# A change to a kernel

A Trainium2 kernel in raw Bass. Each change is traced through the code before it is run; then its result is given, and at the end why.

## The inputs

From the reference program:

~~~python
kernel_name = 'mk_flamingo_gated_d1_seqx_r4_ee61b5'
~~~

The reference program's inputs, by name, type and shape:

~~~text
x: float32 [4, 512, 256]
ctx_1024: float32 [4, 512, 256]
g_xattn: float32 [1]
g_ffn: float32 [1]
L0_xattn_W_proj: float32 [256, 256]
L0_xattn_b_proj: float32 [256]
L0_ffn_Wg: float32 [8, 256]
L0_ffn_W1: float32 [8, 512, 256]
L0_ffn_W2: float32 [8, 512, 256]
L0_ffn_W3: float32 [8, 256, 512]
~~~

## The kernel

This version passes the check below. Parts that the changes do not touch are left out, as marked.

~~~python
from contextlib import ExitStack
import numpy as np
import concourse.bass as bass
from concourse import mybir
F32 = mybir.dt.float32
BF16 = mybir.dt.bfloat16
F16 = mybir.dt.float16
U32 = mybir.dt.uint32
I32 = mybir.dt.int32
ALU = mybir.AluOpType
ACT = mybir.ActivationFunctionType
AX = mybir.AxisListType
P = 128
B, T, D = 4, 512, 256
H, HD, WINDOW = 16, 16, 64
E, FI, TOPK = 8, 512, 2
NTOK = B * T
TPB = T // P
NT = NTOK // P
DB, FB = D // P, FI // P
EPS = 1e-5
Q_SCALE = 1.0 / HD ** 0.5
QUAD = 32
BAND = QUAD + 2 * WINDOW
PARTS = 6 * HD
ROWS = PARTS + 3
GROUP = 4
NG = H // GROUP
SLOTS_OF = (((0, 1, 2), (3, 5), (4,)), ((2, 3, 4), (1, 5), (0,)))
NEG = -1e30
REGION = NTOK + P
NTILES = NTOK * TOPK // P + E - 1
SPARE = E - 1
ROW = D + 2
CHUNK = DB * FI
NCHUNKS = 3 * E
STAGES = (0, 1, 2, 0, 1, 2, 0, 1, 3, 4, 5, 6, 2, 0, 1, 3)
def stage_of(i):
    n = i - E
    before = [m for m in range(n) if STAGES[m] == STAGES[n]]
    return STAGES[n], len(before) + 1, before[-1] + E if before else (E - 1 if STAGES[n] == 2 else None)
X_SCALE = 2.0 ** 11
SPLIT_ORDER = ([(0, e) for e in range(E)] + [(w, e) for w in (1, 2) for e in range(E // 2)] +
               [(w, e) for w in (1, 2) for e in range(E // 2, E)])
C_ID, C_MS, C_MT = 0, P, P + 3 * BAND
C_UP = C_MT + 2 * P
C_ONE = C_UP + P
NCB = C_ONE + P
C_IOTA, C_REG = NCB, NCB + E
C_TILE = C_REG + E
C_DEST = C_TILE + NTILES
C_P = C_DEST + NT
NCF = C_P + 1
SHEADS = [(0, 3), (3, 3), (6, 3), (9, 3), (12, 2), (14, 2)]
NS = len(SHEADS)
P_BUFS = 3
def constants():
    c = np.zeros((P, NCF), np.float32)
    p = np.arange(P)
    c[:, C_ID:C_ID + P] = np.eye(P)
    for kind in range(3):
        ms = c[:, C_MS + kind * BAND:C_MS + (kind + 1) * BAND]
        col = np.arange(BAND)[None, :]
        q = (p % QUAD)[:, None]
        ms[(col < q) | (col > q + 2 * WINDOW)] = NEG
        key = (p // QUAD * QUAD)[:, None] - WINDOW + col
        if kind == 0:
            ms[key < 0] = NEG
        if kind == 2:
            ms[key >= P] = NEG
    col = np.arange(2 * P)[None, :]
    mt = c[:, C_MT:C_MT + 2 * P]
    mt[(col < p[:, None]) | (col > p[:, None] + 2 * WINDOW)] = NEG
    c[:, C_UP:C_UP + P] = p[:, None] < p[None, :]
    c[:, C_ONE:C_ONE + P] = 1.0
    c[:, C_IOTA:C_IOTA + E] = np.arange(E)
    c[:, C_REG:C_REG + E] = np.arange(E) * REGION
    c[:, C_TILE:C_TILE + NTILES] = np.arange(NTILES)
    c[:, C_DEST:C_DEST + NT] = (np.arange(NT)[None, :] * P + p[:, None]).astype(np.int32).view(np.float32)
    c[:, C_P] = p
    pad = np.zeros((E + SPARE, P, ROW), np.float32)
    pad[:, :, D] = (NTOK + p[None, :]).astype(np.int32).view(np.float32)
    return c, pad
SCAN_UNIT = ((6, 7, 8, 9, 10, 11, 12, 13), (0, 1, 1, 2, 2, 3, 3, 4), (0, 1, 1, 2, 2, 3, 3, 4))
LOAD_UNIT = ((6, 7, 8, 9, 10, 11, 12, 13), (6, 7, 8, 9, 10, 11, 12, 13))
PREPARE = {2: ["ln1"], 3: ["xn"], 4: ["qturn"], 13: ["kpart1"], 14: ["ksplit", "qpart1"], 15: ["qsplit"]}
def prepare(b, names):
    made = {"kpart1": ("part1", b, 0), "ksplit": ("split", b, 0), "qpart1": ("part1", b, 1), "qsplit": ("split", b, 1)}
    return [made.get(name, (name, b)) for name in names]
def schedule():
    steps = [("ln1", 0), ("part1", 0, 0), ("split", 0, 0), ("stack", 0, 0), ("xn", 0), ("vcopy", 0), ("qturn", 0),
             ("part1", 0, 1), ("split", 0, 1), ("stack", 0, 1), ("ln1", 1), ("xn", 1)]
    between = {2: [("part1", 1, 0)], 6: [("split", 1, 0), ("stack", 1, 0), ("vcopy", 1)],
               10: [("qturn", 1), ("part1", 1, 1)], 13: [("split", 1, 1), ("stack", 1, 1)]}
    for u in range(NS * TPB):
        steps += [("smax", 0, u)] + between.get(u, [])
    steps += [("mrow", 0), ("mturn", 0)]
    splits = 0
    for b in range(B):
        first, last = (1, 10) if b == 0 else (5, 13)
        taken = 0
        for v in range(4 * NG):
# ... lines 103 to 128 left out
            if b + 1 < B and v == last - 1:
                steps.append(("mrow", b + 1))
            if b + 1 < B and v == last:
                steps.append(("mturn", b + 1))
            if b < B - 1:
                steps += [("wscan", E * b + e) for e in range(E) if SCAN_UNIT[b][e] == v]
                if b < B - 2:
                    steps += [("wload", E * (b + 1) + e) for e in range(E) if LOAD_UNIT[b][e] == v]
                if b == B - 2:
                    steps += {15: [("wpower",)]}.get(v, [])
            else:
                steps += {0: [("wturn",)], 1: [("wcast",)]}.get(v, [])
                if v >= 2:
                    steps.append(("whigh", splits))
                    splits += 1
            if b + 2 < B:
                steps += prepare(b + 2, PREPARE.get(v, []))
    steps.append(("pv", B - 1, 4 * NG - 1))
    steps.append(("yout", B - 1, NG - 1))
    b = B - 1
    highs, lows = iter(range(splits, NCHUNKS)), iter(range(splits - 1, NCHUNKS))
    last = [("yturn", b, NG - 1), "high", ("ynorm", b, NG - 1), ("pturn", b, 0), ("pturn", b, 1), "high", "low", "low",
            ("proj", b, 0), "high", "low", ("proj", b, 1), ("ln2", b), "high", "low", ("xn2", b), "high", "low", ("gturn", b, 0),
            ("gturn", b, 1), "high", ("gate", b, 0), ("gate", b, 1), ("top2", b, 0), ("gates", b, 0), ("rank", b, 0),
            "high", "low", ("scores2", b), ("top2", b, 1), ("gates", b, 1), ("rank", b, 1), ("send", b, 0),
            ("send", b, 1), ("table",)]
    for step in last:
        steps.append(("whigh", next(highs)) if step == "high" else ("wlow", next(lows)) if step == "low" else step)
    steps += [("whigh", i) for i in highs] + [("wlow", i) for i in lows]
    return steps
def routed(b, part):
    if b == B - 1:
        return TPB // 2 * part, TPB // 2 * (part + 1), b + part
    return 0, TPB, b
def post(b, v):
    steps = [[], [("yturn", b, NG - 1), ("ynorm", b, NG - 1)], [("pturn", b, 0)], [("proj", b, 0), ("pturn", b, 1)],
             [("proj", b, 1)], [("ln2", b)], [("xn2", b)], [("gturn", b, 0)], [("gate", b, 0)], [("gturn", b, 1)],
             [("gate", b, 1)], [("top2", b, 0)], [("rank", b, 0), ("gates", b, 0), ("send", b, 0)]]
    return steps[v] if v < len(steps) else []
def build(nc, x, ctx_in, ctx_t, g_xattn, g_ffn, wp, bp, wg, w1, w2, w3, cst, pad, ones, out, xs):
    steps = schedule()
    pm_use = {}
    for step in steps:
        if step[0] in ("wturn", "wcast", "mturn", "yturn", "pturn", "proj", "gturn", "gate", "rank"):
            pm_use[step] = len(pm_use) + 1
    with ExitStack() as stack:
        def sb(name, shape, dt=F32):
            return stack.enter_context(nc.sbuf_tensor(name, shape, dt))
        def bank(name, n=1):
            return stack.enter_context(nc.psum_tensor(name, [P, 512 * n], F32))
        def sem(name):
            return stack.enter_context(nc.semaphore(name))
        CF, CB = sb("CF", [P, NCF]), sb("CB", [P, NCB], BF16)
        X = sb("X", [P, NT, D])
        C = sb("C", [P, 2, TPB, D])
        VA = sb("VA", [P, 2, TPB, H, 2 * HD])
        XN = sb("XN", [P, TPB, DB, HD, H // DB])
        PART = sb("PART", [P, 2, 3, DB, T], BF16)
        RES = sb("RES", [P, DB, T])
        QS = sb("QS", [P, 2, H, T], BF16)
        KS = sb("KS", [P, 2, H, T], BF16)
        PR = sb("PR", [P, P_BUFS, GROUP, 2 * P])
        W1S = sb("W1S", [P, 1 + E, CHUNK])
        CT = W1S[:, 0, :].rearrange("p (b t) -> p b t", b=DB)
        WRAW = W1S[:, 1:1 + E, :]
        WP, WG, BT = sb("WP", [P, DB, D]), sb("WG", [P, DB, E]), sb("BT", [P, D])
        YS = sb("YS", [P, T])
        YN = sb("YN", [P, TPB, D])
        YR = sb("YR", [P, TPB, GROUP])
        TS = sb("TS", [P, 2, DB, P])
        XR = sb("XR", [P, TPB, TOPK, ROW])
        XRH = [XR[:, :, k, 0:D].bitcast(F16) for k in range(TOPK)]
# ... lines 201 to 203 left out
        VE, RS, HALF = sb("VE", [P, 2, TPB]), sb("RS", [P, B, TPB]), sb("HALF", [P, TPB])
        VE2, RS2 = sb("VE2", [P, TPB]), sb("RS2", [P, TPB])
        GT = sb("GT", [P, 2])
        TG = sb("TG", [P, 2])
        MX, MR = sb("MX", [P, 2, TPB, H]), sb("MR", [P, TPB, H])
        MS = sb("MS", [P, TPB, 3, H], BF16)
        MT = sb("MT", [3 * H, 2, T], BF16)
        SC = sb("SC", [P, TPB, E])
        M8, I8 = sb("M8", [P, TPB, 8]), sb("I8", [P, TPB, 8], U32)
        IDF = sb("IDF", [P, TPB, TOPK])
        OH = sb("OH", [P, TOPK, TPB, E])
        PICK = sb("PICK", [P, TPB, E])
        AB, AC = sb("AB", [P, TPB, E], BF16), sb("AC", [P, TPB + 1, E], BF16)
        DF = sb("DF", [P, TPB])
        EX = sb("EX", [P, TPB])
        G2 = sb("G2", [P, TPB, TOPK])
        SLOT, HIT = sb("SLOT", [P, TPB, E]), sb("HIT", [P, TPB, E])
        POSF, POS = sb("POSF", [P, TPB, TOPK]), sb("POS", [P, TPB, TOPK], U32)
        MXW, MW = sb("MXW", [P, 3, E]), sb("MW", [P, 3])
        WE = sb("WE", [P, 3], I32)
        EM, DG = sb("EM", [3, 1]), sb("DG", [3, 3])
        WE2 = sb("WE2", [P, 3])
        UP = sb("UP", [P, 3], I32)
        DOWN = sb("DOWN", [P, 3])
        IDH = sb("IDH", [P, P], F16)
        PPOS = sb("PPOS", [1, E], I32)
        CNT, TIL, END = sb("CNT", [P, E]), sb("TIL", [P, E], I32), sb("END", [P, E])
        TILF, ONE8 = sb("TILF", [P, E]), sb("ONE8", [P, E])
        PAST, BEF = sb("PAST", [1, NTILES, E]), sb("BEF", [1, NTILES, E])
        TE, TB, TR = sb("TE", [1, NTILES]), sb("TB", [1, NTILES]), sb("TR", [1, NTILES])
        TX = sb("TX", [1, 2, NTILES], I32)
        XG = sb("XG", [P, NTILES, 2])
        WF = [W1S[:, :, :].rearrange("p e i -> p (e i)").bitcast(F16),
              KS[:, :, :, :].rearrange("p a h t -> p (a h t)").bitcast(F16),
              QS[:, :, :, :].rearrange("p a h t -> p (a h t)").bitcast(F16)]
        arena = VA[:, :, :, :, :].rearrange("p a t h c -> p (a t h c)")
        STAGE = [C[:, 0, :, :].rearrange("p t d -> p (t d)"), C[:, 1, :, :].rearrange("p t d -> p (t d)"),
                 W1S[:, E, :]] + [arena[:, CHUNK * i:CHUNK * (i + 1)] for i in range(4)]
        SIL = arena[:, 0:2 * FI].rearrange("p (n i) -> p n i", n=2)
        HS = arena[:, 2 * FI:4 * FI].rearrange("p (n i) -> p n i", n=2)
        HH = arena[:, 4 * FI:8 * FI].bitcast(F16).rearrange("p (n s i) -> p n s i", n=4, s=2)
        arena2 = PR[:, :, :, :].rearrange("p a h t -> p (a h t)")
        XT = arena2[:, 0:4 * D].bitcast(F16).rearrange("p (n s b t) -> p n s b t", n=4, s=2, b=DB)
        YO = arena2[:, 4 * D:8 * D].rearrange("p (n d) -> p n d", n=4)
        HT = [half.bitcast(F16).rearrange("p (n s b t) -> p n s b t", n=2, s=2, b=FB)[:, i]
              for half in (W1S[:, E, :], arena2[:, 8 * D:12 * D]) for i in range(2)]
        PAD = PART[:, :, :, :, :].rearrange("p s n b t -> p (s n b t)").bitcast(F32)[:, 0:E * ROW].rearrange(
            "p (e r) -> p e r", e=E)
        PT = [bank("PT0"), bank("PT1")]
        PS = [bank("PS0"), bank("PS1")]
        PK = [bank("PK0"), bank("PK1")]
        PY = bank("PY")
        PM = bank("PM")
# ... lines 257 to 265 left out
        def bank_of(step):
            return tail.get(step, PM)
        def ts_of(step):
            return tail_ts[step[2]] if step in tail else TS
        P1, P2 = [PT[0], PS[0]], [PT[1], PS[1]]
        PYO = [PY, PM]
# ... lines 272 to 296 left out
        w_raw_in = [sem(f"w_raw_in{e}") for e in range(E)]
        stage_in = [sem(f"stage_in{i}") for i in range(max(STAGES) + 1)]
        w_scanned, w_power, em_ready, scales_ready, w_high, w_low = (sem(n) for n in (
            "w_scanned", "w_power", "em_ready", "scales_ready", "w_high", "w_low"))
        gates_ready = sem("gates_ready")
        xhigh_ready, xlow_ready = sem("xhigh_ready"), sem("xlow_ready")
        table_ready, tile_admitted = sem("table_ready"), sem("tile_admitted")
        xt_in = [sem(f"xt_in{i}") for i in range(4)]
        xg_in = [sem(f"xg_in{i}") for i in range(8)]
        ht_in = [sem(f"ht_in{i}") for i in range(4)]
        f_h1, f_sil, f_h2, f_hs, f_high, f_low, f_y, f_yo = (sem(n) for n in (
            "f_h1", "f_sil", "f_h2", "f_hs", "f_high", "f_low", "f_y", "f_yo"))
        x_out, f_added = sem("x_out"), sem("f_added")
        ident = CF[:, C_ID:C_ID + P]
        ident_b = CB[:, C_ID:C_ID + P]
        block = stack.enter_context(nc.Block())
        def raw(i):
            w, e = SPLIT_ORDER[i]
            return WRAW[:, e, :] if w == 0 else STAGE[stage_of(i)[0]]
        def keys_of(t, j):
            lo = P * t + QUAD * j - WINDOW
            return max(0, -lo), min(BAND, T - lo), lo
        def queries_of(kt):
            lo, hi = max(0, P * kt - WINDOW), min(T, P * kt + P + WINDOW)
            return lo, hi, lo - (P * kt - WINDOW)
        def pad_rows(queue, experts):
            queue.wait_ge(pad_in, 16)
            queue.wait_ge(ends_ready, 1)
            for e in experts:
                row = queue.value_load(PPOS[0:1, e:e + 1], min_val=e * REGION, max_val=e * REGION + NTOK)
                queue.dma_start(xs[bass.ds(row, P), :], PAD[:, e, :]).then_inc(spare_out, 16)
        @block.sync
        def _(sp):
            sp.dma_start(X[:, 0:TPB, :], x[0:T, :].rearrange("(t p) d -> p t d", p=P)).then_inc(x_in[0], 16)
            sp.dma_start(CT[:, :, :], ctx_t[:, :, 0:T]).then_inc(ct_in[0], 16)
            sp.dma_start(CF[:, :], cst[:, :]).then_inc(const_in, 16)
            sp.dma_start(C[:, 0, :, :], ctx_in[0:T, :].rearrange("(t p) d -> p t d", p=P)).then_inc(ctx_in_ready[0], 16)
            sp.dma_start(KS[PARTS:ROWS, :, :, :].rearrange("p a h t -> p (a h t)").bitcast(I32), ones
# ... lines 335 to 338 left out
            for step in steps:
# ... lines 340 to 344 left out
                elif step[0] == "wturn":
                    for side in range(2):
                        sp.wait_ge(stack_in[side], 96 * B)
                    sp.dma_start(PAD[:, :, :], pad[0:E].rearrange("e p r -> p e r")).then_inc(pad_in, 16)
                elif step[0] == "whigh":
                    i = step[1]
# ... lines 351 to 356 left out
                    if before is not None:
                        sp.wait_ge(w_low, before + 1)
                    elif stage >= 3:
                        sp.wait_ge(pv_done, 16 * B)
# ... lines 361 to 390 left out
                elif step[0] == "mturn":
# ... lines 392 to 396 left out
                    if b == 0:
                        for e in range(E):
                            sp.dma_start(WRAW[:, e], w2[:, e].rearrange("p b i -> p (b i)")).then_inc(w_raw_in[e], 16)
                        sp.dma_start(xs[E * REGION:E * REGION + SPARE * P, :],
                                     pad[E:E + SPARE].rearrange("e p r -> (e p) r")).then_inc(spare_out, 16)
                    if b + 2 < B:
                        sp.wait_ge(v_ready, b + 1)
                        sp.dma_start(C[:, b % 2, :, :], ctx_in[(b + 2) * T:(b + 3) * T, :].rearrange(
                            "(t p) d -> p t d", p=P)).then_inc(ctx_in_ready[b + 2], 16)
            pad_rows(sp, range(E // 2))
            sp.wait_ge(table_ready, 1)
            sp.wait_ge(sent, 16 * NT * TOPK)
            sp.wait_ge(spare_out, 16 * (1 + E))
            def row_of(j):
                return sp.value_load(TX[0:1, 0, j:j + 1], min_val=0, max_val=(E * REGION + (SPARE - 1) * P))
            def load(j, row):
                sp.dma_start_transpose(XT[:, j % 4, :, :, :].rearrange("p s b t -> p (s b) t"),
                                       xs[bass.ds(row, P), 0:D].bitcast(F16)).then_inc(xt_in[j % 4], 16)
            def turn_h(j):
                if j >= 4:
                    sp.wait_ge(f_y, j - 3)
                sp.wait_ge(f_low, j + 1)
                sp.dma_start_transpose(HT[j % 4][:, :, :, :].rearrange("p s b t -> p (s b) t"),
                                       HH[:, j % 4, :, :].rearrange("p s i -> p (s i)")).then_inc(ht_in[j % 4], 16)
            for j in range(4):
                load(j, row_of(j))
            for j in range(NTILES):
                row = row_of(j + 4) if j + 4 < NTILES else None
                turn_h(j)
                if row is not None:
                    load(j + 4, row)
            sp.wait_ge(x_out, 16 * B)
            sp.wait_ge(f_added, 16 * NTILES)
        @block.gpsimd
        def _(pool):
            done = [0]
            def chain(ins):
                done[0] += 1
                ins.then_inc(pool_step, 1)
                pool.wait_ge(pool_step, done[0])
            pool.memset(HALF[:, :], -0.5).then_inc(setup_done, 1)
            pool.memset(AC[:, 0, :], 0.0).then_inc(setup_done, 1)
            pool.memset(ONE8[:, :], 1.0).then_inc(setup_done, 1)
            pool.wait_ge(setup_done, 3)
            for step in steps:
                kind = step[0]
                if kind == "ln1":
                    b = step[1]
                    pool.wait_ge(var_ready, b + 1)
                    pool.tensor_tensor(RS[:, b, :], VE[:, b % 2, :], HALF[:, :], ALU.pow).then_inc(rstd_ready, 1)
                elif kind == "vcopy":
                    b = step[1]
                    if b == 0:
                        pool.memset(VA[:, :, :, :, HD:2 * HD], 1.0).then_inc(setup_done, 1)
                    pool.wait_ge(ctx_in_ready[b], 16)
                    if b >= 2:
                        pool.wait_ge(pv_done, 16 * (b - 1))
                    pool.tensor_copy(VA[:, b % 2, :, :, 0:HD], C[:, b % 2, :, :].rearrange(
                        "p t (h c) -> p t h c", h=H)).then_inc(v_ready, 1)
                elif kind == "qturn":
                    b = step[1]
                    pool.wait_ge(xn_ready, 4 * (b + 1))
                    pool.wait_ge(bias_done, 1)
                    xt = X[:, 4 * b:4 * b + 4, :]
                    pool.tensor_tensor(xt, xt, BT[:, :].unsqueeze(1).to_broadcast([P, TPB, D]),
                                       ALU.add).then_inc(x_biased, 1)
                elif kind == "ln2":
                    b = step[1]
                    pool.wait_ge(var2_ready, b + 1)
                    pool.tensor_tensor(RS2[:, :], VE2[:, :], HALF[:, :], ALU.pow).then_inc(rstd2_ready, 1)
                    pool.dma_start(out[b * T:(b + 1) * T, :].rearrange("(t p) d -> p t d", p=P),
                                   X[:, TPB * b:TPB * (b + 1), :]).then_inc(x_out, 16)
                elif kind == "gturn" and step[2] == 1:
                    b = step[1]
                    pool.wait_ge(xlow_ready, b + 1)
                    pool.tensor_copy(XRH[1][:, :, D:2 * D], XRH[0][:, :, D:2 * D]).then_inc(rows_copied, 1)
                elif kind == "send":
                    b = step[1]
                    t0, t1, n = routed(*step[1:])
                    pool.wait_ge(pos_ready, n + 1)
                    pool.wait_ge(gates_ready, n + 1)
                    pool.wait_ge(rows_copied, b + 1)
                    for t in range(t0, t1):
                        for k in range(TOPK):
                            pool.indirect_dma_start(
                                xs[:, :], bass.IndirectOffsetOnAxis(POS[:, t, k:k + 1], 0),
                                XR[:, t, k, :], None).then_inc(sent, 16)
            def scatter(j):
                pool.wait_ge(f_yo, j + 1)
                if j:
                    pool.wait_ge(f_added, 16 * j)
                pool.sem_inc(tile_admitted, 1)
                pool.indirect_dma_start(out[:, :], bass.IndirectOffsetOnAxis(XG[:, j, 0:1].bitcast(U32), 0),
                                        YO[:, j % 4, :], None, compute_op=ALU.add).then_inc(f_added, 16)
            pool.wait_ge(x_out, 16 * B)
            for j in range(NTILES):
                scatter(j)
        @block.scalar
        def _(act):
            for step in steps:
                kind = step[0]
                if kind in ("pturn", "gturn") and step[1] < B - 2:
                    act.wait_ge(pm_full, pm_use[step])
                    nc.scalar.activation(TS[:, :, :, :], PM[:, :].rearrange("p (t b q) -> p t b q", t=2, b=DB),
                                         ACT.Copy).then_inc(pm_free, 1)
                if kind == "part1":
# ... lines 503 to 528 left out
                elif kind == "yout":
                    b, g = step[1:]
                    act.wait_ge(pv_done, 16 * b + 4 * g + 4)
                    if b + g > 0:
                        before = 4 * b + g - 1
                        act.wait_ge(pm_free, pm_use["yturn", before // NG, before % NG])
                    nc.scalar.activation(YS[:, :], PY[:, :], ACT.Copy).then_inc(y_out, 1)
                elif kind == "gturn":
                    b, k = step[1:]
# ... lines 538 to 560 left out
            def beside(j):
                row = act.value_load(TX[0:1, 0, j:j + 1], min_val=0, max_val=(E * REGION + (SPARE - 1) * P))
                act.dma_start(XG[:, j, :], xs[bass.ds(row, P), D:D + 2]).then_inc(xg_in[j % 8], 16)
            def silu(j):
                act.wait_ge(f_h1, j + 1)
                nc.scalar.activation(SIL[:, j % 2, :], P1[j % 2][:, :], ACT.Silu, scale=DOWN[:, 0:1]).then_inc(f_sil, 1)
            def high(j):
                act.wait_ge(f_hs, j + 1)
                if j >= 4:
                    act.wait_ge(ht_in[j % 4], 16 * (j // 4))
                nc.scalar.activation(HH[:, j % 4, 0, :], HS[:, j % 2, :], ACT.Copy).then_inc(f_high, 1)
            act.wait_ge(table_ready, 1)
            act.wait_ge(sent, 16 * NT * TOPK)
            act.wait_ge(spare_out, 16 * (1 + E))
            for j in range(4):
# ... lines 576 to 584 left out
        def _(dve):
            done = [0]
            use = [0]
            def chain(ins):
                done[0] += 1
                ins.then_inc(dve_step, 1)
                dve.wait_ge(dve_step, done[0])
            def pm_used():
                use[0] += 1
                dve.wait_ge(pm_full, pm_use[("yturn",) + step[1:] if step[0] == "ynorm" else step])
            def table():
                chain(nc.vector.tensor_scalar(TIL[:, :], CNT[:, :], 1.0 / P, (P - 1) / P - (P - 1) / (2 * P),
                                              ALU.mult, ALU.add))
                chain(nc.vector.tensor_copy(TILF[:, :], TIL[:, :]))
                chain(nc.vector.tensor_tensor_scan(END[:, :], ONE8[:, :], TILF[:, :], 0.0, ALU.mult, ALU.add))
                chain(nc.vector.tensor_tensor(
                    PAST[:, :, :], CF[0:1, C_TILE:C_TILE + NTILES].unsqueeze(2).to_broadcast([1, NTILES, E]),
                    END[0:1, :].unsqueeze(1).to_broadcast([1, NTILES, E]), ALU.is_ge))
                chain(nc.vector.tensor_reduce(TE[:, :], PAST[:, :, :], AX.X, ALU.add))
                chain(nc.vector.tensor_tensor(BEF[:, :, :], PAST[:, :, :],
                                              TILF[0:1, :].unsqueeze(1).to_broadcast([1, NTILES, E]), ALU.mult))
                chain(nc.vector.tensor_reduce(TB[:, :], BEF[:, :, :], AX.X, ALU.add))
                chain(nc.vector.tensor_tensor(TB[:, :], CF[0:1, C_TILE:C_TILE + NTILES], TB[:, :], ALU.subtract))
                chain(nc.vector.tensor_scalar(TB[:, :], TB[:, :], float(P), None, ALU.mult))
                chain(nc.vector.scalar_tensor_tensor(out=TR[:, :], in0=TE[:, :], scalar=float(REGION), in1=TB[:, :],
                                                     op0=ALU.mult, op1=ALU.add))
                chain(nc.vector.tensor_copy(TX[:, 0, :], TR[:, :]))
                nc.vector.tensor_scalar(TX[:, 1, :], TE[:, :], float(E - 1), None, ALU.min).then_inc(table_ready, 1)
            for step in steps:
                kind = step[0]
                if kind == "ln1":
                    b = step[1]
                    dve.wait_ge(x_in[b], 16)
                    for t in range(TPB):
                        last = nc.vector.bn_stats(ST1[:, t, :], X[:, 4 * b + t, :])
# ... lines 620 to 622 left out
                    chain(last)
                    nc.vector.tensor_scalar(VE[:, b % 2, :], MV[:, b, :, 1], EPS, None, ALU.add).then_inc(var_ready, 1)
                elif kind == "xn":
                    b = step[1]
# ... lines 627 to 630 left out
                    for t in range(TPB):
                        nc.vector.tensor_scalar(
                            XN[:, t, :, :, :], X[:, 4 * b + t, :].rearrange("p (h b c) -> p b c h", b=DB, h=H // DB),
                            MV[:, b, t, 0:1], RS[:, b, t:t + 1], ALU.subtract, ALU.mult).then_inc(xn_ready, 1)
                    if b == 0:
                        dve.wait_ge(const_in, 16)
                        nc.vector.tensor_copy(CB[:, :], CF[:, 0:NCB]).then_inc(cb_ready, 1)
                        nc.vector.tensor_copy(IDH[:, :], ident).then_inc(cb_ready, 1)
                elif kind == "split":
# ... lines 640 to 653 left out
                    if (b, side) == (0, 1):
                        dve.wait_ge(tanh_done, 1)
                        nc.vector.tensor_scalar(BT[:, :], BT[:, :], TG[:, 0:1], None, ALU.mult).then_inc(bias_done, 1)
                elif kind == "smax":
                    b, t, u = step[1], step[2] // NS, step[2] % NS
# ... lines 659 to 661 left out
                    nc.vector.tensor_reduce(
                        MX[:, b % 2, t, h0:h0 + nh],
                        PS[i % 2][:, 0:nh * BAND].rearrange("p (h c) -> p h c", h=nh),
                        AX.X, ALU.max).then_inc(max_taken, 1)
                elif kind == "mrow":
                    b = step[1]
# ... lines 668 to 682 left out
                elif kind == "ynorm":
# ... lines 684 to 687 left out
                    nc.vector.tensor_tensor(
                        YN[:, :, g * 64:(g + 1) * 64].rearrange("p t (h c) -> p t h c", h=GROUP),
                        y[:, :, :, 0:HD], YR[:, :, :].unsqueeze(3).to_broadcast([P, TPB, GROUP, HD]),
                        ALU.mult).then_inc(pm_free, 1)
                elif kind in ("pturn", "gturn") and step[1] < B - 2:
                    use[0] += 1
# ... lines 694 to 697 left out
                elif kind == "proj":
# ... lines 699 to 701 left out
                    nc.vector.scalar_tensor_tensor(
                        out=X[:, i:i + 2, :], in0=bank_of(step)[:, :].rearrange("p (t d) -> p t d", t=2), scalar=TG[:, 0:1],
                        in1=X[:, i:i + 2, :], op0=ALU.mult, op1=ALU.add).then_inc(pm_free, 1)
                    dve.wait_ge(pm_free, use[0])
                elif kind == "ln2":
# ... lines 707 to 712 left out
                    chain(last)
                    nc.vector.tensor_scalar(VE2[:, :], MV2[:, :, 1], EPS, None, ALU.add).then_inc(var2_ready, 1)
                elif kind == "xn2":
                    b = step[1]
# ... lines 717 to 720 left out
                    for t in range(TPB):
                        nc.vector.tensor_scalar(XN2[:, t, :], X[:, 4 * b + t, :], MV2[:, t, 0:1],
                                                RS2[:, t:t + 1], ALU.subtract, ALU.mult).then_inc(xn2_ready, 1)
                elif kind == "wscan":
                    i = step[1]
                    dve.wait_ge(w_raw_in[i % E], 16 * (i // E + 1))
                    nc.vector.tensor_reduce(MXW[:, (i // E + 1) % 3, i % E:i % E + 1], WRAW[:, i % E], AX.X, ALU.max,
                                            apply_absolute_value=True).then_inc(w_scanned, 1)
                elif kind == "wpower":
                    dve.wait_ge(w_scanned, NCHUNKS)
                    chain(nc.vector.tensor_reduce(MW[:, :], MXW[:, :, :], AX.X, ALU.max))
                    chain(nc.vector.tensor_scalar(MW[:, :], MW[:, :], 2.0 ** -30, None, ALU.max))
                    nc.vector.tensor_scalar(WE[:, :], MW[:, :].bitcast(I32), 0x7F800000, None,
                                            ALU.bitwise_and).then_inc(w_power, 1)
                elif kind == "wturn":
                    pm_used()
                    nc.vector.tensor_reduce(EM[:, :], PM[0:3, 0:P], AX.X, ALU.max).then_inc(pm_free, 1)
                    dve.wait_ge(pm_free, use[0])
                    nc.vector.tensor_scalar(DG[:, :], CF[0:3, C_ID:C_ID + 3], EM[:, 0:1], None,
                                            ALU.mult).then_inc(em_ready, 1)
                elif kind == "wcast":
                    pm_used()
# ... lines 743 to 750 left out
                    nc.vector.tensor_scalar(DOWN[:, 2:3], DOWN[:, 2:3], WE2[:, 0:1], 2.0 ** -27 * D * D,
                                            ALU.mult, ALU.mult).then_inc(scales_ready, 1)
                elif kind == "wlow":
                    i = step[1]
# ... lines 755 to 757 left out
                    nc.vector.scalar_tensor_tensor(
                        out=WF[w][:, at + CHUNK:at + 2 * CHUNK], in0=raw(i),
                        scalar=UP[:, w:w + 1].bitcast(F32), in1=WF[w][:, at:at + CHUNK],
                        op0=ALU.mult, op1=ALU.subtract).then_inc(w_low, 1)
                elif kind == "table":
                    table()
                elif step == ("gate", B - 1, 1):
                    pass
                elif kind in ("gate", "scores2"):
# ... lines 767 to 769 left out
                    if half == 0:
                        dve.wait_ge(xhigh_ready, 2 * b + 1)
                        nc.vector.scalar_tensor_tensor(
                            out=XRH[0][:, :, D:2 * D], in0=XN2, scalar=X_SCALE, in1=XRH[0][:, :, 0:D],
                            op0=ALU.mult, op1=ALU.subtract).then_inc(xlow_ready, 1)
                    pm_used()
                    nc.vector.tensor_copy(SC[:, 2 * half:2 * half + 2, :],
# ... lines 777 to 821 left out
                elif kind == "rank":
# ... lines 823 to 827 left out
                    if b == B - 1 and t1 == TPB:
                        chain(nc.vector.tensor_copy(CNT[:, :], bank_[:, nt * E:nt * E + E]))
                        nc.vector.tensor_tensor(PPOS[:, :], CNT[0:1, :], CF[0:1, C_REG:C_REG + E],
                                                ALU.add).then_inc(ends_ready, 1)
                    nc.vector.tensor_tensor(SLOT[:, t0:t1, :], bank_[:, 0:nt * E].rearrange("p (t e) -> p t e", t=nt),
                                            reg, ALU.add).then_inc(pm_free, 1)
                    dve.wait_ge(pm_free, use[0])
                    for k in range(TOPK):
                        chain(nc.vector.tensor_tensor(HIT[:, t0:t1, :], OH[:, k, t0:t1, :], SLOT[:, t0:t1, :], ALU.mult))
                        chain(nc.vector.tensor_reduce(POSF[:, t0:t1, k], HIT[:, t0:t1, :], AX.X, ALU.add))
                    if b >= 1:
                        dve.wait_ge(sent, 16 * TOPK * TPB * b)
                    nc.vector.tensor_copy(POS[:, t0:t1, :], POSF[:, t0:t1, :]).then_inc(pos_ready, 1)
            def product(j):
                dve.wait_ge(f_sil, j + 1)
                dve.wait_ge(f_h2, j + 1)
                nc.vector.scalar_tensor_tensor(out=HS[:, j % 2, :], in0=P2[j % 2][:, :], scalar=DOWN[:, 1:2],
                                               in1=SIL[:, j % 2, :], op0=ALU.mult, op1=ALU.mult).then_inc(f_hs, 1)
                dve.wait_ge(f_high, j + 1)
                nc.vector.tensor_tensor(HH[:, j % 4, 1, :], HS[:, j % 2, :], HH[:, j % 4, 0, :],
                                        ALU.subtract).then_inc(f_low, 1)
            def gated(j):
                dve.wait_ge(xg_in[j % 8], 16 * (j // 8 + 1))
                if j >= 4:
                    dve.wait_ge(f_added, 16 * (j - 3))
                dve.wait_ge(f_y, j + 1)
                nc.vector.tensor_scalar(YO[:, j % 4, :], PYO[j % 2][:, 0:D], XG[:, j, 1:2], DOWN[:, 2:3],
                                        ALU.mult, ALU.mult).then_inc(f_yo, 1)
            for j in range(NTILES + 3):
                if j < NTILES:
                    product(j)
                if j >= 3:
                    gated(j - 3)
        @block.tensor
        def _(pe):
            use, last_use = [0], [0]
            def pm_take():
                if last_use[0]:
                    pe.wait_ge(pm_free, last_use[0])
                use[0] += 1
                last_use[0] = use[0]
            def keep_warm(n):
                for _ in range(n):
                    nc.tensor.matmul(PY[:, :], ident_b, CB[:, 0:512], start=True, stop=True)
            pe.wait_ge(const_in, 16)
            for step in steps:
                kind = step[0]
                if kind == "qturn":
                    b = step[1]
                    if b:
                        pe.wait_ge(parts_ready[1], 2 * b - 1)
                    for t in range(TPB):
                        pe.wait_ge(xn_ready, 4 * b + t + 1)
                        for blk in range(DB):
                            last = nc.tensor.transpose(PT[blk][:, t * P:(t + 1) * P],
                                                       XN[:, t, blk, :, :].rearrange("p c h -> p (c h)"), ident)
                        last.then_inc(q_turned, 1)
                elif kind == "smax":
                    b, t, u = step[1], step[2] // NS, step[2] % NS
                    if step == ("smax", 0, 0):
                        pe.wait_ge(cb_ready, 1)
                        keep_warm(10)
                        pe.wait_ge(parts_ready[1], 2)
                        keep_warm(22)
# ... lines 892 to 925 left out
                elif kind == "wturn":
                    pe.wait_ge(w_power, 1)
                    pm_take()
                    nc.tensor.transpose(PM[0:3, 0:P], WE[:, :].bitcast(F32), ident).then_inc(pm_full, 1)
                elif kind == "wcast":
                    pe.wait_ge(em_ready, 1)
                    pm_take()
                    nc.tensor.matmul(PM[:, 0:3], CF[0:3, C_ONE:C_ONE + P], DG[:, :], start=True,
                                     stop=True).then_inc(pm_full, 1)
                elif kind == "score":
                    b, v, pair = step[1:]
# ... lines 937 to 979 left out
                elif kind in ("pturn", "gturn"):
                    b, half = step[1:]
                    if kind == "pturn":
                        pe.wait_ge(pm_free, pm_use["yturn", b, NG - 1])
                    elif b == B - 1:
                        pe.wait_ge(xn2_ready, 4 * b + 2 * half + 2)
# ... lines 986 to 1012 left out
                elif kind == "rank":
                    t0, t1, before = routed(*step[1:])
                    bank_, n = bank_of(step), (t1 - t0) * E
                    pe.wait_ge(sel_ready, before + 1)
                    if step in tail:
                        use[0] += 1
# ... lines 1019 to 1026 left out
                    nc.tensor.matmul(bank_[:, n:n + E], CB[:, C_ONE:C_ONE + P], AC[:, t1, :],
                                     start=False, stop=True, skip_group_check=True).then_inc(pm_full, 1)
            def expert(j):
                return pe.value_load(TX[0:1, 1, bass.ds(j, 1)], min_val=0, max_val=E - 1)
            def products(bank_, turned, blocks, w, e, n, done):
                pairs = [(blk, s, t) for blk in range(blocks) for s, t in ((0, 0), (0, 1), (1, 0))]
                for i, (blk, s, t) in enumerate(pairs):
                    last = nc.tensor.matmul(bank_[:, 0:n], turned[:, s, blk, :],
                                            WF[w][:, bass.ds(e * (2 * CHUNK) + t * CHUNK + blk * n, n)],
                                            start=(i == 0), stop=(i == len(pairs) - 1))
                last.then_inc(done, 1)
            def hidden(j, r, e):
                pe.wait_ge(xt_in[r % 4], 4 * (j - r % 4) + 16)
                products(P1[r % 2], XT[:, r % 4], DB, 0, e, FI, f_h1)
                products(P2[r % 2], XT[:, r % 4], DB, 1, e, FI, f_h2)
            def outputs(j, r, e):
                pe.wait_ge(ht_in[r % 4], 4 * (j - r % 4) + 16)
                products(PYO[r % 2], HT[r % 4], FB, 2, e, D, f_y)
            pe.wait_ge(pm_free, use[0])
            pe.wait_ge(cb_ready, 2)
            pe.wait_ge(table_ready, 1)
            pe.wait_ge(sent, 16 * NT * TOPK)
            keep_warm(8)
            pe.wait_ge(w_low, NCHUNKS)
            first = [expert(j) for j in range(3)]
            hidden(0, 0, first[0])
            hidden(1, 1, first[1])
            pe.wait_ge(f_hs, 1)
            hidden(2, 2, first[2])
            def steady(j, r, again=True):
                e_next, e = expert(j + 3), expert(j)
                pe.wait_ge(f_hs, j + 2)
                hidden(j + 3, r + 3, e_next)
                if again:
                    pe.wait_ge(f_yo, j - 1)
                outputs(j, r, e)
# ... lines 1063 to 1074 left out
_OUT = (B, T, D)
def kernel(**inputs):
# ... lines 1077 to 1079 left out
    def rows(w, blocks):
        w = np.swapaxes(w, -1, -2)
        w = w.reshape(*w.shape[:-2], blocks, P, w.shape[-1])
        return np.ascontiguousarray(np.moveaxis(w, -2, 0))
    cst, pad = constants()
    arrays = {
        "x": np.ascontiguousarray(a["x"].reshape(NTOK, D)),
        "ctx_in": np.ascontiguousarray(a["ctx_1024"].reshape(NTOK, D)),
        "ctx_t": np.ascontiguousarray(a["ctx_1024"].reshape(NTOK, H // DB, DB, HD).transpose(3, 1, 2, 0).reshape(
            P, DB, NTOK)),
        "g_xattn": np.ascontiguousarray(a["g_xattn"]),
        "g_ffn": np.ascontiguousarray(a["g_ffn"]),
        "wp": rows(a["L0_xattn_W_proj"], DB),
        "bp": np.ascontiguousarray(a["L0_xattn_b_proj"]),
        "wg": rows(a["L0_ffn_Wg"], DB),
        "w1": rows(a["L0_ffn_W1"], DB),
        "w2": rows(a["L0_ffn_W2"], DB),
        "w3": rows(a["L0_ffn_W3"], FB),
        "cst": cst,
        "pad": pad,
        "ones": np.full((3, B // 2 * H * T // 2), 0x3F803F80, np.int32),
    }
    nc = _bacc.Bacc("TRN2", target_bir_lowering=False, num_devices=1)
    args = {k: nc.dram_tensor(k, v.shape, mybir.dt.from_np(v.dtype), kind="ExternalInput").ap()
            for k, v in arrays.items()}
    out = nc.dram_tensor("out", (NTOK + P, D), F32, kind="ExternalOutput").ap()
    xs = nc.dram_tensor("xs", (E * REGION + SPARE * P, ROW), F32, kind="Internal").ap()
    build(nc, out=out, xs=xs, **args)
    r = _run(nc, [arrays], core_ids=[0])
    return r.results[0]["out"][:NTOK].reshape(_OUT)
~~~

## The check

Each version is built for the chip and then run in the instruction-level simulator with its race detector on. The run must end, and the outputs must be finite and agree with the reference within bounds. A version can fail by a data race, a semaphore race, a deadlock, NaN or inf, wrong values, a read of memory that it has not written, or a refusal by the build. The simulator fills memory that was never written with NaN and refuses most reads of bytes that still belong to an earlier tile.

## Change 1, to the kernel above

~~~diff
--- before.py
+++ after.py
@@ -49,7 +49,8 @@
 C_IOTA, C_REG = NCB, NCB + E
 C_TILE = C_REG + E
 C_DEST = C_TILE + NTILES
-C_P = C_DEST + NT
+C_HALF = C_DEST + NT
+C_P = C_HALF + NTILES
 NCF = C_P + 1
 SHEADS = [(0, 3), (3, 3), (6, 3), (9, 3), (12, 2), (14, 2)]
 NS = len(SHEADS)
@@ -77,9 +78,11 @@
     c[:, C_REG:C_REG + E] = np.arange(E) * REGION
     c[:, C_TILE:C_TILE + NTILES] = np.arange(NTILES)
     c[:, C_DEST:C_DEST + NT] = (np.arange(NT)[None, :] * P + p[:, None]).astype(np.int32).view(np.float32)
+    c[:, C_HALF:C_HALF + NTILES] = np.arange(NTILES) % 2 * 0.5 - 0.25
     c[:, C_P] = p
     pad = np.zeros((E + SPARE, P, ROW), np.float32)
-    pad[:, :, D] = (NTOK + p[None, :]).astype(np.int32).view(np.float32)
+    spare = np.maximum(np.arange(E + SPARE) - E, 0)
+    pad[:, :, D] = (NTOK + spare[:, None] * P + p[None, :]).astype(np.int32).view(np.float32)
     return c, pad
 SCAN_UNIT = ((6, 7, 8, 9, 10, 11, 12, 13), (0, 1, 1, 2, 2, 3, 3, 4), (0, 1, 1, 2, 2, 3, 3, 4))
 LOAD_UNIT = ((6, 7, 8, 9, 10, 11, 12, 13), (6, 7, 8, 9, 10, 11, 12, 13))
@@ -138,7 +141,7 @@
                     steps += {15: [("wpower",)]}.get(v, [])
             else:
                 steps += {0: [("wturn",)], 1: [("wcast",)]}.get(v, [])
-                if v >= 2:
+                if 2 <= v < 4 * NG - 1:
                     steps.append(("whigh", splits))
                     splits += 1
             if b + 2 < B:
@@ -146,8 +149,8 @@
     steps.append(("pv", B - 1, 4 * NG - 1))
     steps.append(("yout", B - 1, NG - 1))
     b = B - 1
-    highs, lows = iter(range(splits, NCHUNKS)), iter(range(splits - 1, NCHUNKS))
-    last = [("yturn", b, NG - 1), "high", ("ynorm", b, NG - 1), ("pturn", b, 0), ("pturn", b, 1), "high", "low", "low",
+    highs, lows = iter(range(splits, NCHUNKS)), iter(range(splits, NCHUNKS))
+    last = ["high", ("yturn", b, NG - 1), "high", ("ynorm", b, NG - 1), ("pturn", b, 0), ("pturn", b, 1), "high", "low", "low",
             ("proj", b, 0), "high", "low", ("proj", b, 1), ("ln2", b), "high", "low", ("xn2", b), "high", "low", ("gturn", b, 0),
             ("gturn", b, 1), "high", ("gate", b, 0), ("gate", b, 1), ("top2", b, 0), ("gates", b, 0), ("rank", b, 0),
             "high", "low", ("scores2", b), ("top2", b, 1), ("gates", b, 1), ("rank", b, 1), ("send", b, 0),
@@ -231,7 +234,7 @@
         TILF, ONE8 = sb("TILF", [P, E]), sb("ONE8", [P, E])
         PAST, BEF = sb("PAST", [1, NTILES, E]), sb("BEF", [1, NTILES, E])
         TE, TB, TR = sb("TE", [1, NTILES]), sb("TB", [1, NTILES]), sb("TR", [1, NTILES])
-        TX = sb("TX", [1, 2, NTILES], I32)
+        TX, TN = sb("TX", [1, 3, NTILES], I32), sb("TN", [1, NTILES], I32)
         XG = sb("XG", [P, NTILES, 2])
         WF = [W1S[:, :, :].rearrange("p e i -> p (e i)").bitcast(F16),
               KS[:, :, :, :].rearrange("p a h t -> p (a h t)").bitcast(F16),
@@ -306,7 +309,8 @@
         ht_in = [sem(f"ht_in{i}") for i in range(4)]
         f_h1, f_sil, f_h2, f_hs, f_high, f_low, f_y, f_yo = (sem(n) for n in (
             "f_h1", "f_sil", "f_h2", "f_hs", "f_high", "f_low", "f_y", "f_yo"))
-        x_out, f_added = sem("x_out"), sem("f_added")
+        x_out = sem("x_out")
+        f_added = [sem("f_added0"), sem("f_added1")]
         ident = CF[:, C_ID:C_ID + P]
         ident_b = CB[:, C_ID:C_ID + P]
         block = stack.enter_context(nc.Block())
@@ -426,7 +430,8 @@
                 if row is not None:
                     load(j + 4, row)
             sp.wait_ge(x_out, 16 * B)
-            sp.wait_ge(f_added, 16 * NTILES)
+            for r in range(2):
+                sp.wait_ge(f_added[r], 16 * ((NTILES + 1 - r) // 2))
         @block.gpsimd
         def _(pool):
             done = [0]
@@ -482,12 +487,16 @@
                                 xs[:, :], bass.IndirectOffsetOnAxis(POS[:, t, k:k + 1], 0),
                                 XR[:, t, k, :], None).then_inc(sent, 16)
             def scatter(j):
+                before = pool.value_load(TX[0:1, 2, j:j + 1], min_val=16, max_val=16 * NTILES) if j else None
                 pool.wait_ge(f_yo, j + 1)
+                if j >= 2:
+                    pool.wait_ge(f_added[j % 2], 16 * (j // 2))
                 if j:
-                    pool.wait_ge(f_added, 16 * j)
+                    pool.wait_ge(f_added[(j + 1) % 2], before)
                 pool.sem_inc(tile_admitted, 1)
                 pool.indirect_dma_start(out[:, :], bass.IndirectOffsetOnAxis(XG[:, j, 0:1].bitcast(U32), 0),
-                                        YO[:, j % 4, :], None, compute_op=ALU.add).then_inc(f_added, 16)
+                                        YO[:, j % 4, :], None, compute_op=ALU.add).then_inc(f_added[j % 2], 16)
+            pool.wait_ge(table_ready, 1)
             pool.wait_ge(x_out, 16 * B)
             for j in range(NTILES):
                 scatter(j)
@@ -604,6 +613,9 @@
                 chain(nc.vector.tensor_tensor(BEF[:, :, :], PAST[:, :, :],
                                               TILF[0:1, :].unsqueeze(1).to_broadcast([1, NTILES, E]), ALU.mult))
                 chain(nc.vector.tensor_reduce(TB[:, :], BEF[:, :, :], AX.X, ALU.add))
+                chain(nc.vector.scalar_tensor_tensor(out=TN[:, :], in0=TB[:, :], scalar=0.5,
+                                                     in1=CF[0:1, C_HALF:C_HALF + NTILES], op0=ALU.mult, op1=ALU.add))
+                chain(nc.vector.tensor_scalar(TX[:, 2, :], TN[:, :], 1.0, 16.0, ALU.max, ALU.mult))
                 chain(nc.vector.tensor_tensor(TB[:, :], CF[0:1, C_TILE:C_TILE + NTILES], TB[:, :], ALU.subtract))
                 chain(nc.vector.tensor_scalar(TB[:, :], TB[:, :], float(P), None, ALU.mult))
                 chain(nc.vector.scalar_tensor_tensor(out=TR[:, :], in0=TE[:, :], scalar=float(REGION), in1=TB[:, :],
@@ -849,7 +861,7 @@
             def gated(j):
                 dve.wait_ge(xg_in[j % 8], 16 * (j // 8 + 1))
                 if j >= 4:
-                    dve.wait_ge(f_added, 16 * (j - 3))
+                    dve.wait_ge(f_added[j % 2], 16 * ((j - 4) // 2 + 1))
                 dve.wait_ge(f_y, j + 1)
                 nc.vector.tensor_scalar(YO[:, j % 4, :], PYO[j % 2][:, 0:D], XG[:, j, 1:2], DOWN[:, 2:3],
                                         ALU.mult, ALU.mult).then_inc(f_yo, 1)
@@ -866,11 +878,17 @@
                     pe.wait_ge(pm_free, last_use[0])
                 use[0] += 1
                 last_use[0] = use[0]
-            def keep_warm(n):
+            def keep_warm(n, bank_=PY):
                 for _ in range(n):
-                    nc.tensor.matmul(PY[:, :], ident_b, CB[:, 0:512], start=True, stop=True)
+                    nc.tensor.matmul(bank_[:, :], ident_b, CB[:, 0:512], start=True, stop=True)
+            idle = {("pv", B - 1, 4 * NG - 1): (3, PK[0]), ("yturn", B - 1, NG - 1): (3, PK[0]),
+                    ("pturn", B - 1, 1): (3, PK[0]), ("proj", B - 1, 1): (10, PK[0]), ("gturn", B - 1, 1): (3, PS[0])}
             pe.wait_ge(const_in, 16)
-            for step in steps:
+            for before, step in zip([None] + steps, steps + [None]):
+                if before in idle:
+                    keep_warm(*idle[before])
+                if step is None:
+                    break
                 kind = step[0]
                 if kind == "qturn":
                     b = step[1]
@@ -1102,7 +1120,7 @@
     nc = _bacc.Bacc("TRN2", target_bir_lowering=False, num_devices=1)
     args = {k: nc.dram_tensor(k, v.shape, mybir.dt.from_np(v.dtype), kind="ExternalInput").ap()
             for k, v in arrays.items()}
-    out = nc.dram_tensor("out", (NTOK + P, D), F32, kind="ExternalOutput").ap()
+    out = nc.dram_tensor("out", (NTOK + SPARE * P, D), F32, kind="ExternalOutput").ap()
     xs = nc.dram_tensor("xs", (E * REGION + SPARE * P, ROW), F32, kind="Internal").ap()
     build(nc, out=out, xs=xs, **args)
     r = _run(nc, [arrays], core_ids=[0])
~~~

### Trace

1. The hunks in order.
- Constants: a new column block `C_HALF` of `NTILES` columns in `CF`, with `C_P` and `NCF` moved up by 39.
- `pad`: column D now gets `NTOK + spare*P + p`.
- Schedule: `whigh` in the last batch stops at v = 14. The tail list gains a leading "high", and `lows` starts at `splits`.
- SBUF: `TX` grows to 3 rows, and `TN` [1, 39] int32 is new.
- Semaphores: `f_added` becomes a pair by tile parity. The SP tail, `scatter` and `gated` follow it.
- Pool: waits `table_ready` and loads `before` from `TX[0:1, 2, j]`.
- DVE `table()`: two new instructions.
- PE: `keep_warm` takes a bank, with extra calls on `PK[0]` and `PS[0]`, and the loop becomes a `zip`.
- `out`: `NTOK + SPARE*P` rows.

2. Constants. NCB is 928, `C_IOTA` 928, `C_REG` 936, `C_TILE` 944, `C_DEST` 983, `C_HALF` 999, `C_P` 1038 and NCF 1039. `constants()` fills 999..1037 with -0.25 for even j and +0.25 for odd j. `CF` is loaded by SP under `const_in`. DVE waited `const_in` at `xn` 0, long before `table()`, so the new read finds written bytes.

3. Tile counts. NTILES = 2048*2/128 + 7 = 39. At the new instruction `TB[j]` is still the sum of `TILF` over experts that end at or before j, which is the first tile of j's expert. The chained rewrite of `TB` comes afterwards. `TN` = TB*0.5 ± 0.25, written as int32. Does the conversion round to nearest? `TIL` in the passing code needs it: cnt = 1 gives 0.504 and must give 1, while cnt = 128 gives 1.496 and must give 1.
- Even j: TB = 4 gives 1.75 → 2, and the odd tiles below 4 are 1 and 3. TB = 5 gives 2.25 → 2, again 1 and 3.
- Odd j: TB = 4 gives 2.25 → 2 (tiles 0, 2). TB = 5 gives 2.75 → 3 (0, 2, 4).
- TB = 0, even j: -0.25 → 0, raised to 1 by `ALU.max`.

So `TX[2, j]` is 16 times the number of other-parity tiles in earlier experts, at least 16. No value is near a tie.

4. Legality of these instructions. Both are VectorE operations with SBUF operands starting at partition 0, and the values stay far below 2^24, where the Trainium skill says integer operands are exact in VectorE's fp32 arithmetic. Each is inside `chain`, which waits on `dve_step`; the skill warns that the drain does not make a same-engine read after write safe, so these waits matter. `TX` row 2 is complete before the last instruction raises `table_ready`. Pool waits `table_ready` ≥ 1 before its first `value_load`. Values run from 16 to at most 16*20 = 320, inside 16..624.

5. `scatter` by hand.
- j = 0: waits f_yo ≥ 1 and issues on `f_added[0]`.
- j = 1: waits `f_added[0]` ≥ 16 through the floor of 1, then issues on `f_added[1]`.
- j = 2: waits `f_added[0]` ≥ 16 (tile 0) and `f_added[1]` ≥ before. If tile 2 opens an expert, TB = 2 gives 0.75 → 1, that is 16, so tile 1 is done.
- j = 3: waits `f_added[1]` ≥ 16. With TB = 0 the even wait is 16, already met, and tile 2 may still be in flight.
- j = 20, TB = 20: `f_added[0]` ≥ 160 (tiles 0..18) and `f_added[1]` ≥ 160 (tiles 1..19). Everything before it has landed.
- j = 38: `f_added[0]` ≥ 304, which is 19 even tiles.

Could a wait be met by a mixture of two DMAs' partial counts? The skill warns about two transfers in flight on one semaphore. Each parity waits for all its earlier tiles before the next is issued, so only one DMA per semaphore is in flight. Waits are always whole multiples of 16.

6. What may now overlap is tile j-1 with tile j of one expert, or two spare tiles. The skill says an accumulate loses a write that lands in between, so destination rows must be disjoint. A token picks two different experts, so it appears once per expert. Pad rows sit only in an expert's last tile, going to NTOK + p once each. Another expert's pads come after a wait on all tiles below TB.

Spare tiles have TE = 8 and TB = total, so the first waits for all real tiles, including any pads on NTOK + p. Spare i targets NTOK + 128i + p, distinct for i = 0..6. At least 32 tiles are real, so at most 7 are spare. The largest index, 2048 + 895, lies in `out` with 2944 rows. The enlarged tail is unwritten before the accumulate, as rows NTOK..NTOK+127 were; the host slices `[:NTOK]`, and no real row is derived from it.

7. Would the detector treat an indirect write as covering all of `out`? The row `send`s to `xs` are issued in fours and eights with no waits between them, and the SP pad rows go to register-held rows of `xs` beside them. That kernel passes, which points to actual rows being compared. An accumulate may be modelled differently; some risk remains.

8. Other `f_added` users. `gated(4)` needs tile 0: parity 0, 16*(0+1). `gated(5)` needs tile 1: parity 1, 16. `gated(7)`: parity 1, 32, tiles 1 and 3. `gated(38)`: 16*18 = 288, even tiles 0..34, which includes 34. So each `YO` slot is free before rewriting. SP's tail waits 16*20 and 16*19, summing to 39 tiles. `tile_admitted` now promises tile j-2 rather than j-1; its waiters, if any, are in left-out lines, so that use is not seen.

9. Schedule. v = 2..14 makes `splits` 13, formerly 14. The new first "high" is `whigh` 13, then 14 after `yturn`, as before. `lows` starts at 13 both ways. The in-loop `wlow` steps are left out; if one uses `splits` at v = 15 before the increment, it sees 13 in both versions. The tail takes 8 highs (13..20) and 6 lows (13..18), and the remainder runs to 23. `whigh` 13 uses stage 2, whose predecessor is n = 2, i = 10, needing `w_low` ≥ 11; that is earlier in the loop. It writes `QS` later than before, so no reader of `QS` is newly endangered.

10. PE. `before` is rebound in `rank` after its use, and `zip` rebinds it on the next trip. The last trip breaks at `step is None` after checking `idle`. Are the banks free? `PT`, `PS` and `PK` assignments for scores, and `tail`, are left out. After the last `pv`, the score reads should be past, since `pv` needs the probabilities and ScalarE is strict FIFO. Where tail `pturn`, `proj` and `gturn` write is not printed. Matmuls complete in issue order on PE, so only a pending DVE or ACT reader of `PK[0]` or `PS[0]` could clash. The switch from `PK[0]` to `PS[0]` after `gturn` fits a map in which a later tail step takes `PK[0]`, but it does not prove it. `PS[0]` before `hidden` is rewritten with start=True.

11. Space in bytes per partition. X 16384, C 8192, VA 16384, XN 4096, PART 12288, RES 4096, QS and KS 65536, PR 12288, W1S 36864: 176128. WP, WG, BT 3136, YS 2048, YN 4096, YR 64, TS 2048, XR 8256: 195776. CF 4156, CB 1856, MT 2048: 203836. PAST and BEF 2496, XG 312, TE/TB/TR 468, TX 468, TN 156, MX/MR/MS 1152: 208888. The remaining small tiles are near 2000, about 210900 against about 212,800. Growth is 468. Lines 201 to 203 cannot be added, so the total stays open, though `in0=XN2` used bare suggests a view.

12. Weighing. The riskiest new access is two accumulates into `out` in flight together. It is closed by distinct tokens within an expert, the distinct spare rows, and `pool.wait_ge(f_added[(j + 1) % 2], before)`. The unseen bank map, any `tile_admitted` waiters and space margin are the residual risks; no printed line produces a fault. The forecast is that the version passes, with a data race as the likeliest alternative.

Verdict before the run: it passes the check (chance of passing: 82 in 100).

### Result

The version passed the check. It also gave the right result on a Trainium2 chip.

## Why change 1 passed

A near version failed with a data race:

~~~text
RaceCondition: Single-core race (core 0)
READ(out) without proper synchronization with prior op WRITE(out) that updates f_added1 to 304, but this READ only waited on f_added1 >= 288. Both are SDMA packets (numbered per (queue, engine) ring, over the whole run, in the order their producers registered them): prior is packet #73 on SWDGE queue 0 (qPoolDynamic) engine 0; current is packet #74 on SWDGE queue 0 (qPoolDynamic) engine 0: same ring (engine 0), but no packet from #73 up to (not including) #74 carries DMB, and a bit on the later packet itself orders nothing before it. Remedy: DMB on the earlier packet (or one between them) if t [cut]
[cut]
~~~

From that version to this one:

~~~diff
--- before.py
+++ after.py
@@ -82,5 +82,6 @@
     c[:, C_P] = p
     pad = np.zeros((E + SPARE, P, ROW), np.float32)
-    pad[:, :, D] = (NTOK + p[None, :]).astype(np.int32).view(np.float32)
+    spare = np.maximum(np.arange(E + SPARE) - E, 0)
+    pad[:, :, D] = (NTOK + spare[:, None] * P + p[None, :]).astype(np.int32).view(np.float32)
     return c, pad
 SCAN_UNIT = ((6, 7, 8, 9, 10, 11, 12, 13), (0, 1, 1, 2, 2, 3, 3, 4), (0, 1, 1, 2, 2, 3, 3, 4))
@@ -1120,5 +1121,5 @@
     args = {k: nc.dram_tensor(k, v.shape, mybir.dt.from_np(v.dtype), kind="ExternalInput").ap()
             for k, v in arrays.items()}
-    out = nc.dram_tensor("out", (NTOK + P, D), F32, kind="ExternalOutput").ap()
+    out = nc.dram_tensor("out", (NTOK + SPARE * P, D), F32, kind="ExternalOutput").ap()
     xs = nc.dram_tensor("xs", (E * REGION + SPARE * P, ROW), F32, kind="Internal").ap()
     build(nc, out=out, xs=xs, **args)
~~~

The likeliest break was `scatter`, where two accumulates into `out` can now be in flight at once. Apart from its floor of 16, `pool.wait_ge(f_added[(j + 1) % 2], before)` waits only for other-parity tiles of earlier experts, so consecutive tiles with one `TE` value may overlap and their rows must differ.

Real tiles of one expert hold distinct tokens, and pads occur only in its last tile. Spare tiles all have `TE` = 8, so each is unordered with the next. `pad[:, :, D] = (NTOK + spare[:, None] * P + p[None, :])` gives spare i rows 2048 + 128i + p, i = 0..6. The last is 2943, inside the 2944 rows of `out`.

The near version kept `NTOK + p[None, :]` for every spare. In its message, 304 = 16·19 is the completion of tile 37, the 19th odd tile, and 288 = 16·18 is what tile 38 waited for. That wait means `TB` = 36 or 37 (17.75 and 18.25 both round to 18), so both tiles share one `TE`. They are spares, since the repair changes no other tile's rows, and both accumulated into rows 2048..2175.

The rule comes from the message and a skill page: an accumulate reads its destination and writes it later, sharing a ring does not order its read after an earlier accumulate's write, and without a semaphore wait the rows must be disjoint.

The trace in hindsight. Step 6 decided it: distinct tokens, distinct spare rows.

Step 2 is false: "NCB is 928". `BAND` is 160, so NCB is 1120; C_HALF is 1191, C_P 1230 and NCF 1231, and the "999..1037" fill is 1191..1229. Step 11 inherits this: "CF 4156, CB 1856" should be 4924 and 2240, so "208888" becomes 210040 and the total about 212,100 rather than "about 210900".

The pass settles for this run step 7's doubt about row-level comparison, step 10's bank map and the space left open in step 11. Steps 8 to 11 rested partly on left-out lines.

To carry over. When waits between accumulating DMAs are relaxed to let neighbours overlap, check that every pair left unordered, padding and spare tiles included, names disjoint destination rows, and that the destination tensor holds them.
